# A change to a kernel

A Trainium2 kernel in raw Bass. Each change is traced through the code before it is run; then its result is given, and at the end why.

## The inputs

From the reference program:

~~~python
kernel_name = 'mk_lm_tower_d2_tok_ids256_r4_230e69'
~~~

The reference program's inputs, by name, type and shape:

~~~text
x: int32 [2, 1024]
L0_tok_W: float32 [50257, 64]
L0_attn_Wq: float32 [64, 64]
L0_attn_Wkv: float32 [128, 64]
L0_attn_Wproj: float32 [64, 64]
L0_attn_bproj: float32 [64]
L0_ffn_ln1_w: float32 [64]
L0_ffn_ln2_w: float32 [64]
L0_ffn_wq: float32 [64, 64]
L0_ffn_wk: float32 [32, 64]
L0_ffn_wv: float32 [32, 64]
L0_ffn_wo: float32 [64, 64]
L0_ffn_router_w: float32 [8, 64]
L0_ffn_w1: float32 [8, 170, 64]
L0_ffn_w2: float32 [8, 64, 170]
L0_ffn_w3: float32 [8, 170, 64]
L1_attn_u_w: float32 [192, 64]
L1_attn_u_b: float32 [192]
L1_attn_v_w: float32 [192, 64]
L1_attn_v_b: float32 [192]
L1_attn_o_w: float32 [64, 192]
L1_attn_o_b: float32 [64]
L1_attn_t_w: float32 [64, 64]
L1_attn_t_b: float32 [64]
L1_attn_pos_w: float32 [8, 1]
L1_attn_pos_b: float32 [8]
L1_attn_rpe_lw: float32 [3, 8, 8]
L1_attn_rpe_lb: float32 [3, 8]
L1_attn_out_w: float32 [192, 8]
L1_attn_out_b: float32 [192]
L1_ffn_weight: float32 [64, 64]
L1_ffn_bias: float32 [64]
~~~

## The kernel

This version passes the check below. Parts that the changes do not touch are left out, as marked.

~~~python
from contextlib import ExitStack
import numpy as np
import concourse.bass as bass
from concourse import mybir
F32 = mybir.dt.float32
F32R = mybir.dt.float32r
BF16 = mybir.dt.bfloat16
I32 = mybir.dt.int32
ALU = mybir.AluOpType
ACT = mybir.ActivationFunctionType
AXX = mybir.AxisListType.X
P = 128
B, N, C = 2, 1024, 64
NT = N // P
H1 = 8
NH, NKV, HD = 4, 2, 16
NE, HID = 8, 170
NPAIR = NE // 2
# ... lines 19 to 22 left out
L = N // 2
NB = N // L
NW = 3
STREAMS = 3
V_TILES = (0, 2, 1, 3, 4, 6, 5, 7)
STREAM_WINDOW = (1, 2, 0)
NU = L // 2 // P
NM = L // P
NK = L // P
CONSTANTS = {n: i + 1 for i, n in enumerate(("geo_zero", "geo_ones", "va1_ones", "va2_zero", "va2_ones", "wst_zero",
                                             "wpc_zero"))}
NORMS = {"var1": 1, "var2": 2, "msq2": 3, "var2b": 4, "var3": 5, "var3b": 6, "var4": 7,
         "std1": 1, "std2": 2, "rms2": 3, "rms2b": 4, "std3": 5, "rms3b": 6, "std4": 7}
EARLY_AF = 5
GR = R + 1
NEG = -1.0e30
NTERM = 6
Q_SLOTS = ((1, 4, 1), (4, 6, 1), (0, 1, 1))
K_SLOTS = ((0, 5, 2), (1, 6, 4), (3, 4, 1))
MROW = HD * NTERM
KROWS = MROW + 3
TOPK_OFF = float(NE)
SLICES = ((0, 4), (4, 6), (6, 8))
E_PART = 1027
LOW_CUTS = (1048, 1560, 2584)
LAG = 4
GSLOTS = LAG + 1
ALL_PAIRS = 4 * NPAIR
SUMMED = ALL_PAIRS - 2
DUOS = {(n, n3): None for n in range(ALL_PAIRS) for n3 in range(3)}
DUOS[4, 1], DUOS[5, 1] = 0, 1
for _d in range(2, ALL_PAIRS // 2 - 1):
    DUOS[2 * _d + 2, 1] = _d
DUOS[ALL_PAIRS - 1, 2] = ALL_PAIRS // 2 - 1
TOP_UNITS = [(0, 0, (0, 1, 2, 3)), (0, 1, (0, 1)), (0, 1, (2, 3)), (1, 1, (0, 1)), (1, 1, (2, 3)), (1, 0, (0, 1, 2, 3))]
def row_items(c, heads):
    items = []
    if c == 1:
        items += [(i, (hh,), 0, 512, 0) for i in range(4) for hh in heads]
# ... lines 62 to 66 left out
ROW_ITEMS = [row_items(c, heads) for _, c, heads in TOP_UNITS]
# ... lines 68 to 107 left out
WCOLS = {}
_at = 0
for _n, _w in (("q1", P), ("kv1", 2 * P), ("proj1", P), ("q2", P), ("q2r", P), ("k2", 64), ("k2r", 64), ("v2", 64),
               ("wo2", P), ("v3", 2 * D1), ("u3", 2 * D1), ("o3", 3 * P), ("t3", P), ("w4", P),
               ("bproj", P), ("ub", 2 * D1), ("vb", 2 * D1), ("ob", 1), ("tb", P), ("b4", P), ("ln2", P),
# ... lines 113 to 116 left out
RCOLS = {}
# ... lines 118 to 129 left out
NSPLIT = ECOLS["rt"][1]
def spread(v, dim, n):
    v = v.unsqueeze(dim)
    shape = list(v.shape)
    shape[dim] = n
    return v.broadcast_to(shape)
def build(nc, idx, emb, pe, wpack, rpack, epack, ident, bfc, rope, tm, tu, tk, out):
    with ExitStack() as ctx:
# ... lines 138 to 141 left out
        ps = ctx.enter_context(nc.psum_tensor("ps", [P, 8, 512], F32))
# ... lines 143 to 152 left out
        xc = sb("xc", [P, NT, B, C])
        sq = sb("sq", [P, NT, B, C])
        x1 = sb("x1", [P, NT, B, C])
        xT = sb("xT", [P, N])
        st = sb("st", [P, 12, NT * B])
        rw = sb("rw", [P, 8, NT * B * NE])
        def W(name, lo=0, hi=None):
            a, b = WCOLS[name]
            return w[:, a + lo:(b if hi is None else a + hi)]
# ... lines 162 to 164 left out
        def E(name, lo=0, hi=None):
# ... lines 166 to 175 left out
        def plan(region, *parts):
            at, views = 0, []
# ... lines 178 to 199 left out
        us, vs, osp, prd = plan(arena, ([NT, 384], F32), ([NT, 384], F32), ([NB * NK, 2, 384], F32), ([4, 2, 384], F32))
        _, yT3 = plan(arena, ([NT, 384], F32), ([NT, 3, P], F32))
# ... lines 202 to 205 left out
        tmp = sb("tmp", [P, N])
# ... lines 207 to 212 left out
        halves = sb("halves", [P, 8])
# ... lines 214 to 223 left out
        veo, vsum, y3, ssum = plan(share, ([2, NB, NU, 384], F32), ([2, NU, 384], F32), ([2, 384], F32), ([2, 2, 384], F32))
# ... lines 225 to 230 left out
        def S(name):
            if name not in names:
                names[name] = sem(name)
            return names[name]
        def mm(o, l, r, start=True, stop=True, **kw):
            return nc.tensor.matmul(o, l, r, start=start, stop=stop, **kw)
        block = ctx.enter_context(nc.Block())
        @block.sync
        def _(sp):
# ... lines 240 to 248 left out
            at = 3 * P + B * NPAIR * P
            for b in range(B):
                sp.dma_start(kst[MROW:KROWS, b * NKV:b * NKV + NKV].rearrange("p g t -> p (g t)").rearrange("p (n t) -> p n t", t=P),
                             spread(bfc[0:65:32, at:at + P], 1, NKV * N // P)).then_inc(ld_ones, 16)
            for a, (lo, hi) in enumerate(SLICES):
                sp.wait_ge(gathered[a], 16 * B * (hi - lo))
# ... lines 255 to 262 left out
            def stack_q(b, c, hh, done):
                at = 16 * (b * NH + hh)
                sp.dma_start(qst[0:MROW, c, b * NH + hh],
                             pieces_q[c][at:at + 16].rearrange("p n t -> p (n t)")).then_inc(S("stacks%d" % done), 16)
            def stack_k(b, c, g, done):
                at = 64 * c + 16 * (b * NKV + g)
                sp.dma_start(kst[0:MROW, b * NKV + g, c * 512:(c + 1) * 512],
                             pieces_k[at:at + 16].rearrange("p n t -> p (n t)")).then_inc(S("stacks%d" % done), 16)
# ... lines 271 to 299 left out
            for a in range(2):
                sp.wait_ge(S("final%d" % a), 1)
                sp.dma_start(out[:, a * 512:(a + 1) * 512],
                             sq[:, 4 * a:4 * a + 4].rearrange("p j b c -> p (j b c)")).then_inc(S("stored"), 16)
            sp.wait_ge(S("stored"), 32)
        @block.gpsimd
        def _(pool):
            def step(ins):
                chain[0] += 1
                ins.then_inc(pool_chain, 1)
                pool.wait_ge(pool_chain, chain[0])
# ... lines 311 to 322 left out
            nc.gpsimd.memset(halves[:], 0.5).then_inc(S("halves"), 1)
# ... lines 324 to 328 left out
            for a, (lo, hi) in enumerate(SLICES):
                pool.wait_ge(gathered[a], 16 * B * (hi - lo))
            pool.wait_ge(S("constants"), CONSTANTS["va2_ones"])
            def duplicate(n):
                pcs, (first, end, by), value = ((pieces_q0, Q_SLOTS[0], 1), (pieces_k, K_SLOTS[0], 2), (pieces_q1, Q_SLOTS[0], 5))[n]
                pool.wait_ge(S("rounded"), value)
                nc.gpsimd.tensor_copy(pcs[:, first + by:end:by], spread(pcs[:, first], 1, 2)).then_inc(S("copies"), 1)
            def split_low(lo, hi):
                nc.gpsimd.tensor_tensor(e_lo[:, lo:hi], e_raw[:, lo:hi], e_hi[:, lo:hi].bitcast(F32), ALU.subtract).then_inc(S("e_low"), 1)
# ... lines 338 to 352 left out
            pool.wait_ge(S("af_done"), 2 * NK + 2)
            split_low(LOW_CUTS[2], NSPLIT)
            def late_constants():
# ... lines 356 to 359 left out
                bias = W("ub", 0, 4 * D1).rearrange("p (x b c) -> p x b c", x=2, b=B)[0:96, :, 0]
                left = xc[0:96].rearrange("p j b c -> p (j b c)")[:, 0:2 * D1].rearrange("p (x c) -> p x c", x=2)
                pool.wait_ge(S("constants"), CONSTANTS["wpc_zero"])
                step(nc.gpsimd.tensor_copy(uvb[:], bias))
                step(nc.gpsimd.tensor_tensor(left, bias, uvb[:], ALU.subtract))
                step(nc.gpsimd.tensor_copy(uvb[32:64], left[32:64]))
                step(nc.gpsimd.tensor_copy(uvb[64:96], left[64:96]))
                step(nc.gpsimd.tensor_tensor(left[64:96], left[64:96], uvb[64:96], ALU.subtract))
                nc.gpsimd.tensor_copy(uvb[64:96], left[64:96]).then_inc(S("bias_pieces"), 1)
                pool.wait_ge(S("bias_pieces"), 1)
            def top_pieces(m):
# ... lines 371 to 380 left out
                step(nc.gpsimd.tensor_tensor(x, x, pcs[:, 0], ALU.subtract))
                step(nc.gpsimd.tensor_copy(pcs[:, 1], x))
                nc.gpsimd.tensor_tensor(pcs[:, 2], x, pcs[:, 1], ALU.subtract).then_inc(S("top_pieces"), 1)
# ... lines 384 to 414 left out
            for n in range(STREAMS * NK):
                kt, x = n // STREAMS, n % STREAMS
                pool.wait_ge(S("prd"), 2 * (n + 1))
                if x < 2:
                    dst = osp[:, (1 - x) * NK + kt]
                else:
                    dst = ssum[:, kt % 2]
                    if kt >= 2:
                        pool.wait_ge(S("spectra0"), kt - 1)
                        pool.wait_ge(S("spectra1"), kt - 1)
                p1, p2 = prd[:, 2 * (n % 2)], prd[:, 2 * (n % 2) + 1]
                nc.gpsimd.tensor_tensor(dst[:, 0], p1[:, 0], p1[:, 1], ALU.subtract).then_inc(S("part"), 1)
                nc.gpsimd.tensor_tensor(dst[:, 1], p2[:, 0], p2[:, 1], ALU.add).then_inc(S("part"), 1)
                if x == 2:
# ... lines 429 to 441 stand in the diff
        @block.tensor
        def _(pe):
            def transposes(src, banks, ready, done, values=(1, 2)):
                for j in range(NT):
                    if j % 4 == 0:
                        pe.wait_ge(ready, values[j // 4])
                    ins = nc.tensor.transpose(ps[:, banks + j // 4, (j % 4) * P:(j % 4 + 1) * P],
                                              src[:, j].rearrange("p b c -> p (b c)"), idt[:])
                    if j % 4 == 3:
                        ins.then_inc(done, 1)
            def projection(x, weights, banks, done):
                for j in range(NT):
                    if j % 4 == 0:
                        pe.wait_ge(S(x + ("_lo", "_hi")[j // 4]), 1)
                    ins = mm(ps[:, banks + j // 4, (j % 4) * P:(j % 4 + 1) * P], xT[:, j * P:(j + 1) * P], W(weights))
                    if j % 4 == 3:
                        ins.then_inc(done, 1)
            def keep_warm(n, bank):
                for _ in range(n):
                    mm(ps[:, bank], ident_b, bfc_s[:, 0:512])
            pe.wait_ge(ld_rp, 16)
            pe.wait_ge(ld_id, 16)
            for i in range(LAYERS + 1):
                pe.wait_ge(S("r_sq"), i + 1)
                mm(ps[:, 0, 0:2 * P], RP("ones"), rh[:, 1]).then_inc(S("r_ss"), 1)
                if i < LAYERS:
                    pe.wait_ge(S("r_act"), i + 1)
                    mm(ps[:, 1, 0:2 * P], RP("l%d" % i), rh[:, 3]).then_inc(S("r_lin"), 1)
                if i == LAYERS - 1:
                    pe.wait_ge(ld_bf, 16)
                    keep_warm(2, 7)
            transposes(sq, 2, S("n1"), S("T1"))
            pe.wait_ge(ld_w, 16)
            for c in range(2):
                pe.wait_ge(S(("xT1_lo", "xT1_hi")[c]), 1)
                mm(ps[:, 4 + c], W("q1"), xT[:, c * 512:(c + 1) * 512]).then_inc(S("q1"), 1)
            KVB = (0, 1, 2, 3)
            for j in range(NT):
                mm(ps[:, KVB[j // 2], (j % 2) * 256:(j % 2 + 1) * 256], xT[:, j * P:(j + 1) * P], W("kv1")).then_inc(S("kv1"), 1)
            keep_warm(6, 6)
# ... lines 482 to 485 left out
            for j in range(NT):
# ... lines 487 to 489 left out
                ins = mm(ps[:, 6, 0:P + 1], kf1[:, j].rearrange("p b c -> p (b c)"), va1[:, j, 0:P + 1],
# ... lines 491 to 494 left out
            for j in range(NT):
                ins = mm(ps[:, j // 2, (j % 2) * 256:(j % 2) * 256 + 144], qf1[:, j * P:(j + 1) * P], cbd[:])
                if j % 4 == 3:
                    ins.then_inc(S("nd1"), 1)
            keep_warm(4, 6)
            transposes(sq, 4, S("attn1"), S("T1b"))
# ... lines 501 to 503 left out
            for s in range(2):
                for q in range(NM):
                    ins = mm(ps[32 * q:32 * q + 32, 4 + s], geo[:, s, q, :], tm_s[:, s, q, :], tile_position=(0, 32 * q))
                ins.then_inc(S("gf"), 1)
            for q in range(NM):
                a = RCOLS["alt"][0] + 2 * q
                ins = mm(ps[32 * q:32 * q + 32, 6, 0:2], geo[:, 0, q, :], rp[:, a:a + 2], tile_position=(0, 32 * q))
# ... lines 511 to 523 left out
            def queries(c, banks):
                pe.wait_ge(S(("xT2_lo", "xT2_hi")[c]), 1)
                for x, name in enumerate(("q2", "q2r")):
                    mm(ps[:, banks + x], W(name), xT[:, c * 512:(c + 1) * 512]).then_inc(S("qk2"), 1)
# ... lines 528 to 561 left out
            def score_rows(m, n):
                b, c, _ = TOP_UNITS[m]
                i, heads, key0, wd, part = ROW_ITEMS[m][n]
# ... lines 565 to 574 left out
            def top_transpose(m):
# ... lines 576 to 578 left out
                mm(ps[0:n, bank, 0:P], mpc[:, m % 2, 0:n], ident_b).then_inc(S("ring"), 1)
            def score_cols(n):
                k, j = COL_STEPS[n]
                b, c, hp = COL_UNITS[k]
                if n == 0:
                    pe.wait_ge(S("af_done"), 2 * NK + 1)
# ... lines 585 to 687 left out
            def spread_weights(n):
# ... lines 689 to 694 left out
                mm(ps[:, 7], selw(b, pr), wst[:, hf * 512:(hf + 1) * 512]).then_inc(S("wbp"), 1)
# ... lines 696 to 741 left out
            for n, (t, pr) in enumerate(order):
# ... lines 743 to 749 left out
                if n == LAG - 1:
                    pe.wait_ge(S("wpc"), 3)
                    for j in range(NT):
                        ins = mm(ps[0:96, 6 + j // 4, (j % 4) * P:(j % 4 + 1) * P], wpc[:, j].rearrange("p q e -> p (q e)"), ident_b)
                    ins.then_inc(S("wT"), 1)
            last_experts_out()
            keep_warm(22, 6)
            transposes(x1, 2, S("n3"), S("T3"))
            def uv(n):
                tile = V_TILES[n] if n < NT else n - NT
                at = (tile // 4) * L + (1 - tile // 2 % 2) * (L // 2) + tile % 2 * P
                bank = 4 + 2 * (n % 2) if n < NT else 6
                for b in range(B):
                    mm(ps[:, bank + b, 0:D1], xT[64 * b:64 * b + 64, at:at + P],
                       W(("v3", "u3")[n // NT], b * D1, (b + 1) * D1)[64 * b:64 * b + 64],
                       start=True, stop=False, tile_position=(64 * b, 0), skip_group_check=True)
                for b in range(B):
                    ins = mm(ps[:, bank + b, 0:D1], one_rows, uvb[:, 1 - n // NT], start=False, stop=True, skip_group_check=True)
                ins.then_inc(S("uv"), 1)
            pe.wait_ge(S("bias_pieces"), 1)
            for n in range(NT):
                if n >= 2:
                    pe.wait_ge(S("uv_silu"), n - 1)
# ... lines 773 to 775 left out
            pe.wait_ge(S("uv_silu"), NT)
            uv(NT)
            pe.wait_ge(ld_u, 32)
            for n in range(STREAMS * NK):
                kt, x = n // STREAMS, n % STREAMS
# ... lines 781 to 784 left out
                for s in range(2):
                    for u in range(NU):
                        ins = mm(ps[:, 2 * (n % 3) + s, 0:384], tu_s[:, s, u, kt * P:(kt + 1) * P],
                                 vsum[:, s, u] if x == 2 else veo[:, s, x, u], start=(u == 0), stop=(u == NU - 1))
                ins.then_inc(S("spec"), 1)
                if 1 <= n < NT:
                    pe.wait_ge(S("uv_silu"), NT + n)
                    uv(NT + n)
            pe.wait_ge(ld_k, 32)
            def back_transposes(unit):
                if unit == 0:
                    pe.wait_ge(S("prd"), 2 * STREAMS * NK)
                for k in range(2):
                    n = 2 * unit + k
                    pe.wait_ge(S("y3"), n + 1)
                    if n >= 2:
                        pe.wait_ge(S("yT3"), n - 1)
                    for c in range(3):
                        ins = nc.tensor.transpose(ps[:, 4 + n % 2, c * P:(c + 1) * P],
                                                  y3[:, n % 2, c * P:(c + 1) * P], idt[:])
                    ins.then_inc(S("yTp"), 1)
            def output_projection(blk, k):
                n = 4 * blk + 2 * k
                pe.wait_ge(S("yT3"), n + 2)
                for c in range(3):
                    ins = mm(ps[:, 6 + blk, 2 * k * P:2 * k * P + 2 * P], W("o3", c * P, (c + 1) * P), yT3[:, n:n + 2, c, :],
# ... lines 811 to 817 stand in the diff
            def last_projection(a):
                pe.wait_ge(S("h_centred"), a + 1)
                for j in range(4):
                    ins = nc.tensor.transpose(ps[:, 2 + a, j * P:(j + 1) * P], xc[:, 4 * a + j].rearrange("p b c -> p (b c)"), idt[:])
                ins.then_inc(S("T4"), 1)
                pe.wait_ge(S("xT4"), a + 1)
                for j in range(4 * a, 4 * a + 4):
                    ins = mm(ps[:, 4 + a, (j % 4) * P:(j % 4 + 1) * P], xT[:, j * P:(j + 1) * P], W("w4"))
                ins.then_inc(S("o4"), 1)
            for unit in range(NB * NU):
                blk, u = unit // NU, unit % NU
                if unit < 2:
                    pe.wait_ge(S("prd"), 2 * (STREAMS * NK - 2 + unit))
                else:
                    pe.wait_ge(S("inv_read"), unit - 1)
                for kt in range(NK):
                    pe.wait_ge(S("spectra%d" % blk), kt + 1)
# ... lines 835 to 854 stand in the diff
            chain = [0]
            def step(ins):
                chain[0] += 1
                ins.then_inc(act_chain, 1)
                act.wait_ge(act_chain, chain[0])
            def evac(bank, done_wait, value, out_sem, scale=None):
                act.wait_ge(done_wait, value)
                if scale is None:
                    nc.scalar.copy(xT[:, 0:512], ps[:, bank]).then_inc(out_sem, 1)
                else:
                    nc.scalar.activation(xT[:, 0:512], ps[:, bank], ACT.Copy, scale=scale).then_inc(out_sem, 1)
            def squares(i, src):
                for a in range(2):
                    act.wait_ge(S("centred"), 2 * (i - 1 - (i > 2)) + a + 1)
                    nc.scalar.activation(sq[:, 4 * a:4 * a + 4], src[:, 4 * a:4 * a + 4], ACT.Square).then_inc(S("squared"), 1)
            loads = [0]
            def next_function(func):
                nc.scalar.activation(unused[:, loads[0]:loads[0] + 1], idt[0:1, 0:1], func)
                loads[0] += 1
            act.wait_ge(ld_id, 16)
            next_function(ACT.Sqrt)
            def first_squares(a):
                lo, hi = SLICES[a]
                act.wait_ge(S("first_centred"), a + 1)
                nc.scalar.activation(sq[:, lo:hi], xc[:, lo:hi], ACT.Square).then_inc(S("first_squared"), 1)
            act.wait_ge(ld_rp, 16)
            nc.scalar.activation(rh[:, 0], RP("lag"), ACT.Identity, scale=RP("pw"), bias=RP("pb")).then_inc(S("r_h"), 1)
            for i in range(LAYERS):
# ... lines 883 to 885 left out
                nc.scalar.activation(rh[:, 2], ps[:, 0, 0:2 * P], ACT.Sqrt, scale=1.0 / R).then_inc(S("r_rms"), 1)
# ... lines 887 to 894 left out
            nc.scalar.activation(st[:, 3], st[:, 2], ACT.Sqrt).then_inc(S("roots"), 1)
            act.wait_ge(S("r_ss"), LAYERS + 1)
            nc.scalar.activation(rh[:, 2], ps[:, 0, 0:2 * P], ACT.Sqrt, scale=1.0 / R).then_inc(S("r_rms"), 1)
            evac(2, S("T1"), 1, S("xT1_lo"))
            next_function(ACT.Exp)
            act.wait_ge(S("qmin"), 1)
            nc.scalar.activation(qf1[:], tmp[:], ACT.Exp).then_inc(S("qexp"), 1)
# ... lines 902 to 904 left out
            for a in range(2):
                act.wait_ge(S("kf1"), a + 1)
                nc.scalar.copy(va1[:, 4 * a:4 * a + 4, 0:P].rearrange("p j (b c) -> p j b c", b=B),
                               ps[:, 2 * a:2 * a + 2].rearrange("p a (g b k c) -> p (a g) b k c", g=2, b=B, k=2)[:, :, :, 1, :]).then_inc(S("va1"), 1)
            next_function(ACT.Sqrt)
            evac(4, S("T1b"), 1, S("xT1b_lo"))
            def squares_of(i, a):
                act.wait_ge(S("centred"), 2 * (i - 1 - (i > 2)) + a + 1)
                nc.scalar.activation(sq[:, 4 * a:4 * a + 4], xc[:, 4 * a:4 * a + 4], ACT.Square).then_inc(S("squared"), 1)
            squares_of(1, 0)
            for s in range(2):
                act.wait_ge(S("gf"), s + 1)
                nc.scalar.copy(gt[:, s], ps[:, 4 + s]).then_inc(S("gt_done"), 1)
            nc.scalar.copy(gt2[:, 1:P], ps[:, 4, 1:P]).then_inc(S("gt_done"), 1)
            act.wait_ge(S("gf"), 3)
            nc.scalar.copy(gt2[:, 0:1], ps[:, 6, 0:1]).then_inc(S("gt_done"), 1)
# ... lines 921 to 926 left out
            for n in range(EARLY_AF):
                af_copy(n, (2, 6, 4)[n % 3])
                if n == 0:
                    act.wait_ge(S("mean_squares"), NORMS["var2"])
                    nc.scalar.activation(st[:, 3], st[:, 2], ACT.Sqrt).then_inc(S("roots"), 1)
                if n == 1:
                    act.wait_ge(S("mean_squares"), NORMS["msq2"])
                    nc.scalar.activation(st[:, 6], st[:, 5], ACT.Sqrt).then_inc(S("roots"), 1)
            evac(2, S("T2"), 1, S("xT2_lo"), scale=W("ln1"))
            def piece(n, value, pcs, slots, part, src):
                first, end, by = slots[part]
                act.wait_ge(S(("rotated", "rest")[part]), value)
                dst = pcs[:, first:end:by] if part else pcs[:, first]
                nc.scalar.copy(dst, spread(src, 1, 2) if part else src).then_inc(S("rounded"), 1)
# ... lines 941 to 959 left out
            nc.scalar.copy(afx[:, 0], af[:, 0, 0]).then_inc(S("af_done"), 1)
            def y_copy(k):
# ... lines 962 to 965 left out
                nc.scalar.copy(yT[:, k % 4], ps[:, 7]).then_inc(S("yT"), 1)
# ... lines 967 to 983 left out
            next_function(ACT.Sqrt)
            for a in (1, 0):
                act.wait_ge(S("ring_read"), RING_ORDER.index(("o", a, 0)) + 1)
                nc.scalar.activation(sq[:, 4 * a:4 * a + 4], x1[:, 4 * a:4 * a + 4], ACT.Square).then_inc(S("squared"), 1)
            act.wait_ge(S("mean_squares"), NORMS["var2b"])
            nc.scalar.activation(st[:, 3], st[:, 2], ACT.Sqrt).then_inc(S("roots"), 1)
            next_function(ACT.Exp)
            for b in range(B):
                act.wait_ge(S("Te"), b + 1)
                nc.scalar.copy(xs[:, b, 0:512], ps[:, (0, 4)[b]]).then_inc(S("xs_lo"), 1)
            act.wait_ge(S("lmax"), 1)
            nc.scalar.activation(rw[:, 1], rw[:, 0], ACT.Exp).then_inc(S("lexp"), 1)
            next_function(ACT.Silu)
            for n in range(ALL_PAIRS):
                for n3 in range(3):
# ... lines 999 to 1002 left out
                    nc.scalar.activation(sil[:, m % 2], ps[:, m % 2], ACT.Silu).then_inc(S("silu"), 1)
                    if DUOS[n, n3] is not None:
                        for d in (2 * DUOS[n, n3], 2 * DUOS[n, n3] + 1):
# ... lines 1006 to 1008 left out
                            nc.scalar.copy(wb[:, d % 2], ps[:, 7]).then_inc(S("wb"), 1)
                if n == LAG - 1:
                    act.wait_ge(S("wT"), 1)
                    act.wait_ge(S("constants"), CONSTANTS["wst_zero"])
                    nc.scalar.copy(wst[0:96], ps[0:96, 6:8].rearrange("p a t -> p (a t)")).then_inc(S("wst"), 1)
            next_function(ACT.Sqrt)
            squares(3, xc)
            act.wait_ge(S("mean_squares"), NORMS["var3"])
            nc.scalar.activation(st[:, 3], st[:, 2], ACT.Sqrt).then_inc(S("roots"), 1)
            next_function(ACT.Silu)
            act.wait_ge(S("T3"), 1)
            nc.scalar.copy(xT[:, 0:L // 2], ps[:, 2, 0:L // 2][:, ::-1]).then_inc(S("xT3_lo"), 1)
            nc.scalar.copy(xT[:, L // 2:L], ps[:, 2, L // 2:L]).then_inc(S("xT3_lo"), 1)
            def y_columns(n):
                act.wait_ge(S("yTp"), n + 1)
                src = ps[:, 4 + n % 2, 0:384].rearrange("p (c t) -> p c t", c=3)
                nc.scalar.copy(yT3[:, n], src).then_inc(S("yT3"), 1)
            for n in range(2 * NT):
                act.wait_ge(S("uv"), n + 1)
                bank = 4 + 2 * (n % 2) if n < NT else 6
# ... lines 1029 to 1060 stand in the diff
            chain = [0]
            def step(ins):
                chain[0] += 1
                ins.then_inc(dve_chain, 1)
                dve.wait_ge(dve_chain, chain[0])
            def evac(bank, done_wait, value, out_sem, scale=None):
                dve.wait_ge(done_wait, value)
                if scale is None:
                    V.tensor_copy(xT[:, 512:N], ps[:, bank]).then_inc(out_sem, 1)
                else:
                    V.tensor_scalar(xT[:, 512:N], ps[:, bank], scale, None, ALU.mult).then_inc(out_sem, 1)
            def per_token(v):
                return spread(v, 2, C)
            def flat3(t):
# ... lines 1075 to 1077 left out
            def half3(t, a):
                return t[:, 4 * a:4 * a + 4].rearrange("p j b c -> p (j b) c")
# ... lines 1080 to 1083 left out
            def hst(k, a):
                return st[:, k, 8 * a:8 * a + 8]
            def square_sums(i, halves=(0, 1)):
                for n, a in enumerate(halves):
                    dve.wait_ge(S("squared"), 2 * (i - 1) + n + 1)
                    step(V.tensor_reduce(hst(1, a), half3(sq, a), AXX, ALU.add))
            def centre(i, var_sem, complete=None):
                for a in range(2):
                    if complete:
                        complete(a)
                    step(V.tensor_reduce(hst(0, a), half3(h, a), AXX, ALU.add))
                    V.scalar_tensor_tensor(out=half3(xc, a), in0=spread(hst(0, a), 2, C), scalar=-1.0 / C, in1=half3(h, a),
                                           op0=ALU.mult, op1=ALU.add).then_inc(S("centred"), 1)
                square_sums(i)
                V.tensor_scalar(st[:, 2], st[:, 1], 1.0 / C, 1e-5, ALU.mult, ALU.add).then_inc(var_sem, 1)
            def scale_rows(dst, src, k, done):
                for a in range(2):
                    V.tensor_tensor(half3(dst, a), half3(src, a), spread(hst(k, a), 2, C), ALU.mult).then_inc(done, 1)
# ... lines 1102 to 1106 left out
            def weigh(n):
# ... lines 1108 to 1111 left out
                V.tensor_tensor(zp_[:, n % 2], ps[:, 5 + n % 2], wb[:, n % 2], ALU.mult).then_inc(S("zpair"), 1)
            dve.wait_ge(ld_rp, 16)
            def square(i):
# ... lines 1115 to 1117 left out
                V.tensor_tensor(rh[:, 1], rh[:, 0], rh[:, 0], ALU.mult).then_inc(S("r_sq"), 1)
            def normalise(i):
# ... lines 1120 to 1122 left out
                V.scalar_tensor_tensor(out=rh[:, 3], in0=rh[:, 0], scalar=0.0, in1=rh[:, 2], op0=ALU.max,
                                       op1=ALU.mult).then_inc(S("r_act"), 1)
            def embed(a):
                lo, hi = SLICES[a]
                dve.wait_ge(gathered[a], 16 * B * (hi - lo))
                rows = lambda t: t[:, lo:hi].rearrange("p j b c -> p (j b) c")
# ... lines 1129 to 1131 left out
                V.scalar_tensor_tensor(out=rows(xc), in0=spread(total, 2, C), scalar=-1.0 / C, in1=rows(h),
                                       op0=ALU.mult, op1=ALU.add).then_inc(S("first_centred"), 1)
            def first_sums(a):
                lo, hi = SLICES[a]
# ... lines 1136 to 1150 left out
            V.tensor_scalar(st[:, 2], st[:, 1], 1.0 / C, 1e-5, ALU.mult, ALU.add).then_inc(S("mean_squares"), 1)
# ... lines 1152 to 1163 left out
            V.tensor_scalar(tmp[:], qps, 0.0, None, ALU.min).then_inc(S("qmin"), 1)
# ... lines 1165 to 1172 left out
            for a in range(2):
                g = slice(8 * a, 8 * a + 8)
                if a == 1:
                    V.scalar_tensor_tensor(out=rh[:, 3], in0=rh[:, 0], scalar=0.0, in1=rh[:, 2], op0=ALU.max,
                                           op1=ALU.mult).then_inc(S("r_act"), 1)
# ... lines 1178 to 1187 left out
            for d in range(NW):
# ... lines 1189 to 1191 left out
                V.tensor_tensor(geo[:, 1, :, d * GR:d * GR + R], plus, minus, ALU.subtract).then_inc(S("geo_done"), 1)
            dve.wait_ge(S("ctx1"), 1)
            dve.wait_ge(ld_w, 16)
            V.tensor_tensor(cbd[:, 0:P], ps[:, 6, 0:P], W("mask_c"), ALU.mult).then_inc(S("cbd"), 1)
            V.tensor_scalar(cbd[:, P:144], W("mask_k"), ps[:, 6, P:P + 1], None, ALU.mult).then_inc(S("cbd"), 1)
            nd = ps[:, 0:4].rearrange("p a (g x) -> p (a g) x", g=2)
            den = rw[:, 0].rearrange("p (j g) -> p j g", g=16)
            for a in range(2):
# ... lines 1200 to 1203 left out
                V.tensor_tensor(sq[:, js].rearrange("p j b (g d) -> p j (b g) d", d=8),
                                nd[:, js, 0:P].rearrange("p j (g d) -> p j g d", d=8),
                                spread(den[:, js], 3, 8), ALU.mult).then_inc(S("attn1"), 1)
# ... lines 1207 to 1214 left out
            V.tensor_scalar(st[:, 5], st[:, 5], 1.0 / C, 1e-6, ALU.mult, ALU.add).then_inc(S("mean_squares"), 1)
# ... lines 1216 to 1219 left out
            def split_experts(part):
                dve.wait_ge(ld_e, 32)
                at = slice(part * E_PART, min(NSPLIT, (part + 1) * E_PART))
                V.tensor_copy(e_hi[:, at], e_raw[:, at]).then_inc(S("e_high"), 1)
# ... lines 1224 to 1227 left out
            def turn(n, banks, dst, rest, tables):
                dve.wait_ge(S("qk2"), 2 * n + 1)
                V.tensor_tensor(dst, ps[:, banks], tables[0], ALU.mult).then_inc(S("rope_read"), 1)
                dve.wait_ge(S("qk2"), 2 * n + 2)
                V.tensor_tensor(rest, ps[:, banks + 1], tables[1], ALU.mult).then_inc(S("rope_read"), 1)
                dve.wait_ge(S("rope_read"), 2 * n + 2)
                V.tensor_tensor(dst, dst, rest, ALU.add).then_inc(S("rotated"), 1)
            def rest_of(value, x, pcs, slots, rest):
                dve.wait_ge(S("rounded"), value)
                V.tensor_tensor(rest, x, pcs[:, slots[0][0]], ALU.subtract).then_inc(S("rest"), 1)
            def last_piece(value, pcs, slots, rest, done):
                dve.wait_ge(S("rounded"), value)
                V.tensor_tensor(pcs[:, slots[2][0]], rest, pcs[:, slots[1][0]], ALU.subtract).then_inc(done, 1)
# ... lines 1241 to 1251 left out
            def reduce_rows(n, m, item):
                i, heads, _, wd, part = ROW_ITEMS[m][item]
                at = heads[0] - TOP_UNITS[m][2][0]
                src = ps[:, RING_BANKS[n % 3], 0:len(heads) * wd].rearrange("p (h t) -> p h t", t=wd)
                V.tensor_reduce(top_view(m, part)[:, at:at + len(heads), i], src, AXX, ALU.max, negate=True).then_inc(S("ring_read"), 1)
            def divide(n, b, c):
                y = ps[:, RING_BANKS[n % 3]].rearrange("p (j h d) -> p j h d", j=4, h=NH)
                at = 16 * (2 * b + c)
# ... lines 1260 to 1262 left out
                V.tensor_tensor(sq[:, 4 * c:4 * c + 4, b, :].rearrange("p j (h d) -> p j h d", d=HD), y[:, :, :, 0:HD],
                                spread(dn, 3, HD), ALU.mult).then_inc(S("ring_read"), 1)
            for n, (kind, x, y) in enumerate(RING_ORDER):
# ... lines 1266 to 1283 left out
                elif kind == "yT":
                    V.tensor_copy(xT[:, x * 512:(x + 1) * 512], ps[:, bank]).then_inc(S("ring_read"), 1)
# ... lines 1286 to 1288 left out
            V.tensor_scalar(st[:, 2], st[:, 1], 1.0 / C, 1e-6, ALU.mult, ALU.add).then_inc(S("mean_squares"), 1)
            dve.wait_ge(S("roots"), NORMS["rms2b"])
            step(V.reciprocal(st[:, 4], st[:, 3]))
            for a in range(2):
                step(V.tensor_tensor(half3(xc, a), half3(x1, a), spread(hst(4, a), 2, C), ALU.mult))
                step(V.tensor_tensor(halfj(xc, a), halfj(xc, a), spread(W("ln2"), 1, 4), ALU.mult))
                hi, lo = (fhl[:, 4 * a:4 * a + 4, :, q, :].rearrange("p j b c -> p (j b) c") for q in range(2))
                V.tensor_copy(hi.bitcast(F32R), half3(xc, a)).then_inc(S("fhl"), 1)
                dve.wait_ge(S("fhl"), 2 * a + 1)
                V.tensor_tensor(lo, half3(xc, a), hi, ALU.subtract).then_inc(S("fhl"), 1)
            for b in range(B):
                dve.wait_ge(S("Te"), 3 + b)
                V.tensor_copy(xs[:, b, 512:N], ps[:, (1, 5)[b]]).then_inc(S("xs_hi"), 1)
# ... lines 1302 to 1308 left out
            V.tensor_tensor(g3(0), lg, each(st[:, 5]), ALU.subtract).then_inc(S("lmax"), 1)
            gates = [0]
            def gate():
# ... lines 1312 to 1317 left out
                V.tensor_tensor(gh[:, n % GSLOTS, n3], ps[:, 2 + m % 3], sil[:, m % 2], ALU.mult).then_inc(S("gated"), 1)
# ... lines 1319 to 1323 left out
            for k in range(2):
                probs = g3(2 + k)
                step(V.tensor_reduce(st[:, 7 + k], probs, AXX, ALU.max))
                step(V.tensor_tensor(g3(4), probs, each(st[:, 7 + k]), ALU.is_equal))
                gate()
                step(V.scalar_tensor_tensor(out=g3(4), in0=g3(4), scalar=-TOPK_OFF, in1=eidx, op0=ALU.mult, op1=ALU.add))
                step(V.tensor_reduce(st[:, 9], g3(4), AXX, ALU.min))
                gate()
                step(V.tensor_tensor(g3(5 + k), enum, each(st[:, 9]), ALU.is_equal))
                if k == 0:
                    step(V.scalar_tensor_tensor(out=g3(3), in0=g3(5), scalar=-2.0, in1=g3(2), op0=ALU.mult, op1=ALU.add))
                    gate()
            step(V.tensor_tensor(st[:, 7], st[:, 7], st[:, 8], ALU.add))
            step(V.tensor_scalar(st[:, 7], st[:, 7], 1e-9, None, ALU.add))
            gate()
            step(V.reciprocal(st[:, 7], st[:, 7]))
            step(V.tensor_tensor(g3(5), g3(5), g3(6), ALU.add))
            gate()
            step(V.tensor_tensor(g3(5), g3(5), g3(2), ALU.mult))
            step(V.tensor_tensor(g3(7), g3(5), each(st[:, 7]), ALU.mult))
# ... lines 1344 to 1349 left out
            step(V.tensor_tensor(r16, w16, pieces_w[0], ALU.subtract))
# ... lines 1351 to 1353 left out
            V.tensor_tensor(pieces_w[2], r16, pieces_w[1], ALU.subtract).then_inc(S("wpc"), 1)
# ... lines 1355 to 1363 left out
            step(V.reciprocal(st[:, 4], st[:, 3]))
            scale_rows(x1, xc, 4, S("n3"))
            dve.wait_ge(S("T3"), 2)
            V.tensor_copy(xT[:, L:L + L // 2], ps[:, 3, 0:L // 2][:, ::-1]).then_inc(S("xT3_hi"), 1)
            V.tensor_copy(xT[:, L + L // 2:N], ps[:, 3, L // 2:L]).then_inc(S("xT3_hi"), 1)
            for i in range(NB):
                for u in range(NU):
                    dve.wait_ge(S("uv_silu"), 4 * i + 2 * u + 2)
                    a, b = vs[:, 4 * i + u], vs[:, 4 * i + NU + u]
                    V.tensor_tensor(veo[:, 0, i, u], a, b, ALU.add).then_inc(S("folded"), 1)
                    V.tensor_tensor(veo[:, 1, i, u], a, b, ALU.subtract).then_inc(S("folded"), 1)
            dve.wait_ge(S("folded"), 4 * NB)
            for s in range(2):
                V.tensor_tensor(vsum[:, s], veo[:, s, 0], veo[:, s, 1], ALU.add).then_inc(S("folded"), 1)
            def spectra(kt):
                dve.wait_ge(S("part"), 2 * STREAMS * (kt + 1))
                V.tensor_tensor(osp[:, kt], osp[:, kt], ssum[:, kt % 2], ALU.add).then_inc(S("spectra0"), 1)
            dve.wait_ge(S("af_done"), 2 * NK + 2)
            for n in range(STREAMS * NK):
                kt, x = n // STREAMS, n % STREAMS
                d = STREAM_WINDOW[x]
                dve.wait_ge(S("spec"), n + 1)
                pcs = ps[:, 2 * (n % 3):2 * (n % 3) + 2, 0:384].rearrange("p s (b c) -> p s b c", b=B)
                if n >= 2:
                    dve.wait_ge(S("part"), 2 * (n - 1))
                own, cross = (prd[:, 2 * (n % 2) + y].rearrange("p s (b c) -> p s b c", b=B) for y in range(2))
                sc = (afx[:] if kt == 0 else af[:, kt])[:, :, d]
                V.tensor_tensor(own, pcs, spread(af[:, kt, ::-1, d], 2, B), ALU.mult).then_inc(S("prd"), 1)
                V.tensor_tensor(cross, pcs, spread(sc, 2, B), ALU.mult).then_inc(S("prd"), 1)
                if x == 0 and kt >= 1:
                    spectra(kt - 1)
# ... lines 1395 to 1420 stand in the diff
                                ALU.add).then_inc(S("t3_sum"), 1)
            def branch_squares(a):
                dve.wait_ge(S("t3_squared"), a + 1)
                V.tensor_reduce(hst(1, a), half3(sq, a), AXX, ALU.add).then_inc(S("t3_mean"), 1)
            def branch_scale(a):
                dve.wait_ge(S("t3_root"), a + 1)
                step(V.tensor_scalar(hst(3, a), hst(3, a), float(D1) ** -0.5, 1e-8, ALU.mult, ALU.add))
                step(V.reciprocal(hst(4, a), hst(3, a)))
                V.tensor_tensor(half3(xc, a), half3(xc, a), spread(hst(4, a), 2, C), ALU.mult).then_inc(S("t3_scaled"), 1)
# ... lines 1430 to 1465 stand in the diff
            V.tensor_tensor(half2(sq, 1), half2(xc, 1), half2(x1, 1), ALU.add).then_inc(S("final1"), 1)
def positions():
    pos = np.arange(N, dtype=np.float32)[:, None]
    d = np.arange(C)
    inv = np.power(np.float32(10000.0), -((d - d % 2).astype(np.float32) / np.float32(C))).astype(np.float32)
    ang = (pos * inv).astype(np.float32).astype(np.float64)
    pe = np.where(d % 2 == 0, np.sin(ang), np.cos(ang)).astype(np.float32)
    return np.ascontiguousarray(pe.reshape(NT, P, C).transpose(1, 0, 2))
def rope_tables():
    inv = (1.0 / 10000.0 ** (np.arange(0, HD, 2, dtype=np.float32) / HD)).astype(np.float32)
    f = np.outer(np.arange(N, dtype=np.float32), inv).astype(np.float32)
    emb = np.concatenate([f, f], -1)
    sign = np.where(np.arange(HD) < HD // 2, -1.0, 1.0).astype(np.float32)
    t = np.stack([np.tile(np.cos(emb).T, (P // HD, 1)), np.tile((np.sin(emb) * sign).T, (P // HD, 1))], 1)
    return np.ascontiguousarray(t.astype(np.float32))
def fourier_tables():
# ... lines 1482 to 1494 left out
    return (lay(tm, NM), lay(tu, NU), lay(tk, NK),
            alt.reshape(NM, P, 2).transpose(1, 0, 2).reshape(P, -1).astype(np.float32))
def kernel(**inputs):
# ... lines 1498 to 1509 left out
    turned = lambda m: m.reshape(-1, HD, C)[:, rot].reshape(-1, C)
    wp = np.zeros((P, WTOT), f32)
    def put(name, m):
        lo, hi = WCOLS[name]
        wp[:m.shape[0], lo:hi] = m.reshape(m.shape[0], -1)
# ... lines 1515 to 1526 left out
    o3 = twice(a["L1_attn_o_w"].T).reshape(3, P, P).transpose(1, 0, 2)
    put("o3", o3.reshape(P, -1))
# ... lines 1529 to 1533 left out
    put("ob", np.tile(a["L1_attn_o_b"], 2)[:, None])
# ... lines 1535 to 1545 left out
    def rput(name, m):
        lo, hi = RCOLS[name]
# ... lines 1548 to 1612 left out
~~~

## The check

Each version is built for the chip and then run in the instruction-level simulator with its race detector on. The run must end, and the outputs must be finite and agree with the reference within bounds. A version can fail by a data race, a semaphore race, a deadlock, NaN or inf, wrong values, a read of memory that it has not written, or a refusal by the build. The simulator fills memory that was never written with NaN and refuses most reads of bytes that still belong to an earlier tile.

## Change 1, to the kernel above

~~~diff
--- before.py
+++ after.py
@@ -429,13 +429,18 @@
                     pool.wait_ge(S("part"), 2 * (n + 1))
                     nc.gpsimd.tensor_tensor(osp[:, NK + kt], osp[:, NK + kt], dst, ALU.add).then_inc(S("spectra1"), 1)
             pool.wait_ge(S("halves"), 1)
-            for a in range(2):
-                pool.wait_ge(S("t3_mean"), a + 1)
-                nc.gpsimd.tensor_tensor(st[:, 3, 8 * a:8 * a + 8], st[:, 1, 8 * a:8 * a + 8], halves[:], ALU.pow).then_inc(S("t3_root"), 1)
+            pool.wait_ge(S("t3_mean"), 1)
+            nc.gpsimd.tensor_tensor(st[:, 3, 0:8], st[:, 1, 0:8], halves[:], ALU.pow).then_inc(S("t3_root"), 1)
             rows = lambda t, a: t[:, 4 * a:4 * a + 4].rearrange("p j b c -> p j (b c)")
-            for a in range(2):
-                pool.wait_ge(S("h_new"), a + 1)
+            def biased(a):
                 nc.gpsimd.tensor_tensor(rows(x1, a), rows(h, a), spread(W("b4"), 1, 4), ALU.add).then_inc(S("h_biased"), 1)
+            pool.wait_ge(S("h_new"), 1)
+            pool.wait_ge(S("t3_sum"), 2)
+            biased(0)
+            pool.wait_ge(S("h_var"), 1)
+            nc.gpsimd.tensor_tensor(st[:, 3, 0:8], st[:, 2, 0:8], halves[:], ALU.pow).then_inc(S("h_root"), 1)
+            pool.wait_ge(S("h_centred"), 2)
+            biased(1)
             pool.wait_ge(S("w4_scaled"), 1)
             pool.wait_ge(S("h_biased"), 1)
             nc.gpsimd.tensor_tensor(rows(sq, 0), rows(xc, 0), rows(x1, 0), ALU.add).then_inc(S("final0"), 1)
@@ -811,7 +816,7 @@
                              start=(c == 0), stop=(c == 2))
                 ins.then_inc(S("o3"), 1)
             def residual_projection(a):
-                pe.wait_ge(S("d3"), 2 * (a + 1))
+                pe.wait_ge(S("d3"), 4 * (a + 1))
                 for j in range(4):
                     ins = mm(ps[:, a, j * P:(j + 1) * P], tmp[:, (4 * a + j) * P:(4 * a + j + 1) * P], W("t3"))
                 ins.then_inc(S("t3"), 1)
@@ -835,20 +840,21 @@
                     for s in range(2):
                         ins = mm(ps[:, 2 * (unit % 2) + s, 0:384], tk_s[:, s, kt, u * P:(u + 1) * P],
                                  osp[:, blk * NK + kt, s], start=(kt == 0), stop=(kt == NK - 1))
+                    if unit and kt == (NK - 2 if unit < 3 else 0):
+                        back_transposes(unit - 1)
+                    if unit == 3 and kt == 1:
+                        residual_projection(0)
                 ins.then_inc(S("inv"), 1)
-                if unit >= 1:
-                    back_transposes(unit - 1)
-            pe.wait_ge(S("uv_silu"), 2 * NT)
-            output_projection(0, 0)
-            output_projection(0, 1)
+                if unit == 2:
+                    pe.wait_ge(S("uv_silu"), 2 * NT)
+                    output_projection(0, 0)
+                    output_projection(0, 1)
+            output_projection(1, 0)
             back_transposes(NB * NU - 1)
-            output_projection(1, 0)
-            residual_projection(0)
             output_projection(1, 1)
             residual_projection(1)
-            keep_warm(24, 7)
             last_projection(0)
-            keep_warm(4, 7)
+            keep_warm(10, 7)
             last_projection(1)
         @block.scalar
         def _(act):
@@ -1029,32 +1035,42 @@
                 dst = vs[:, V_TILES[n]] if n < NT else us[:, n - NT]
                 nc.scalar.activation(dst.rearrange("p (b c) -> p b c", b=B), ps[:, bank:bank + 2, 0:D1],
                                      ACT.Silu).then_inc(S("uv_silu"), 1)
+            part = lambda t, a: t[:, 4 * a:4 * a + 4]
+            def branch_square(a):
+                act.wait_ge(S("t3_sum"), a + 1)
+                nc.scalar.activation(part(sq, a), part(xc, a), ACT.Square).then_inc(S("t3_squared"), 1)
+            def branch_silu(a):
+                act.wait_ge(S("t3_scaled"), a + 1)
+                nc.scalar.activation(part(xc, a), part(xc, a), ACT.Silu).then_inc(S("t3_silu"), 1)
+            def last_square(a):
+                act.wait_ge(S("h_centred"), a + 1)
+                nc.scalar.activation(part(sq, a), part(xc, a), ACT.Square).then_inc(S("h_squared"), 1)
             for unit in range(NB * NU):
+                if unit >= 1:
+                    y_columns(2 * unit - 2)
+                    y_columns(2 * unit - 1)
+                if unit == 3:
+                    branch_square(0)
                 act.wait_ge(S("inv"), unit + 1)
                 if unit >= 1:
                     act.wait_ge(S("inv_read"), unit)
-                nc.scalar.copy(tmp[:, 0:384], ps[:, 2 * (unit % 2), 0:384]).then_inc(S("inv_even"), 1)
-                for k in range(2):
-                    if unit >= 1:
-                        y_columns(2 * (unit - 1) + k)
-            for n in range(2 * NB * NU - 2, 2 * NB * NU):
-                y_columns(n)
-            part = lambda t, a: t[:, 4 * a:4 * a + 4]
-            for a in range(2):
-                act.wait_ge(S("t3_sum"), a + 1)
-                nc.scalar.activation(part(sq, a), part(xc, a), ACT.Square).then_inc(S("t3_squared"), 1)
-            for a in range(2):
-                act.wait_ge(S("t3_scaled"), a + 1)
-                nc.scalar.activation(part(xc, a), part(xc, a), ACT.Silu).then_inc(S("t3_silu"), 1)
+                nc.scalar.copy(tmp[:, 512:896], ps[:, 2 * (unit % 2), 0:384]).then_inc(S("inv_even"), 1)
+            y_columns(2 * NB * NU - 2)
+            y_columns(2 * NB * NU - 1)
+            branch_silu(0)
             next_function(ACT.Sqrt)
-            for a in range(2):
-                act.wait_ge(S("h_centred"), a + 1)
-                nc.scalar.activation(part(sq, a), part(xc, a), ACT.Square).then_inc(S("h_squared"), 1)
-                act.wait_ge(S("T4"), a + 1)
-                nc.scalar.copy(xT[:, 512 * a:512 * a + 512], ps[:, 2 + a]).then_inc(S("xT4"), 1)
-            for a in range(2):
-                act.wait_ge(S("h_var"), a + 1)
-                nc.scalar.activation(st[:, 3, 8 * a:8 * a + 8], st[:, 2, 8 * a:8 * a + 8], ACT.Sqrt).then_inc(S("h_std"), 1)
+            last_square(0)
+            branch_square(1)
+            act.wait_ge(S("t3_mean"), 2)
+            nc.scalar.activation(st[:, 3, 8:16], st[:, 1, 8:16], ACT.Sqrt).then_inc(S("t3_root"), 1)
+            next_function(ACT.Silu)
+            branch_silu(1)
+            next_function(ACT.Sqrt)
+            last_square(1)
+            act.wait_ge(S("T4"), 2)
+            nc.scalar.copy(xT[:, 512:N], ps[:, 3]).then_inc(S("xT4"), 1)
+            act.wait_ge(S("h_var"), 2)
+            nc.scalar.activation(st[:, 3, 8:16], st[:, 2, 8:16], ACT.Sqrt).then_inc(S("h_std"), 1)
         @block.vector
         def _(dve):
             V = nc.vector
@@ -1395,26 +1411,26 @@
             spectra(NK - 1)
             step(V.tensor_tensor(flat2(h), flat2(h), flat2(x1), ALU.add))
             dve.wait_ge(S("uv_silu"), 2 * NT)
-            for unit in range(NB * NU):
+            def inverse_rows(unit):
                 dve.wait_ge(S("inv_even"), unit + 1)
                 odd = ps[:, 1 + 2 * (unit % 2), 0:384]
                 if unit >= 1:
                     dve.wait_ge(S("yTp"), 2 * unit)
-                step(V.tensor_tensor(y3[:, 0], tmp[:, 0:384], odd, ALU.add))
-                V.tensor_tensor(y3[:, 1], tmp[:, 0:384], odd, ALU.subtract).then_inc(S("inv_read"), 1)
+                at = 4 * (unit // NU) + unit % NU
+                step(V.tensor_tensor(y3[:, 0], tmp[:, 512:896], odd, ALU.add))
+                V.tensor_tensor(y3[:, 0], y3[:, 0], us[:, at], ALU.mult).then_inc(S("y3"), 1)
+                V.tensor_tensor(y3[:, 1], tmp[:, 512:896], odd, ALU.subtract).then_inc(S("inv_read"), 1)
                 dve.wait_ge(S("inv_read"), unit + 1)
-                at = 4 * (unit // NU) + unit % NU
-                V.tensor_tensor(y3[:, 0], y3[:, 0], us[:, at], ALU.mult).then_inc(S("y3"), 1)
                 V.tensor_tensor(y3[:, 1], y3[:, 1], us[:, at + NU], ALU.mult).then_inc(S("y3"), 1)
-            def residual(a):
+            def residual(a, u):
                 lo, mid, hi = 512 * a, 512 * a + 2 * P, 512 * a + 4 * P
-                tiles = lambda v: v.rearrange("p (k t) -> p k t", t=P)
-                o3 = tiles(ps[:, 6 + a])
-                dve.wait_ge(S("o3"), 2 * (a + 1))
-                V.scalar_tensor_tensor(out=tiles(tmp[:, lo:mid][:, ::-1]), in0=tiles(xT[:, lo:mid]), scalar=W("ob"),
-                                       in1=o3[:, 1::2], op0=ALU.subtract, op1=ALU.subtract).then_inc(S("d3"), 1)
-                V.scalar_tensor_tensor(out=tiles(tmp[:, mid:hi]), in0=tiles(xT[:, mid:hi]), scalar=W("ob"),
-                                       in1=o3[:, 0::2], op0=ALU.subtract, op1=ALU.subtract).then_inc(S("d3"), 1)
+                at = slice(u * P, (u + 1) * P)
+                o3 = ps[:, 6 + a].rearrange("p (k t) -> p k t", t=P)
+                dve.wait_ge(S("o3"), 2 * a + u + 1)
+                V.scalar_tensor_tensor(out=tmp[:, lo:mid][:, ::-1][:, at], in0=xT[:, lo:mid][:, at], scalar=W("ob"),
+                                       in1=o3[:, 2 * u + 1], op0=ALU.subtract, op1=ALU.subtract).then_inc(S("d3"), 1)
+                V.scalar_tensor_tensor(out=tmp[:, mid:hi][:, at], in0=xT[:, mid:hi][:, at], scalar=W("ob"),
+                                       in1=o3[:, 2 * u], op0=ALU.subtract, op1=ALU.subtract).then_inc(S("d3"), 1)
             def branch_sum(a):
                 dve.wait_ge(S("t3"), a + 1)
                 V.tensor_tensor(halfj(xc, a), ps[:, a].rearrange("p (j x) -> p j x", j=4), spread(W("tb"), 1, 4),
@@ -1430,36 +1446,46 @@
             def add_branch(a):
                 dve.wait_ge(S("t3_silu"), a + 1)
                 V.tensor_tensor(half2(h, a), half2(h, a), half2(xc, a), ALU.add).then_inc(S("h_new"), 1)
-            def centre_last(a):
-                dve.wait_ge(S("h_new"), a + 1)
-                step(V.tensor_reduce(hst(0, a), half3(h, a), AXX, ALU.add))
-                V.scalar_tensor_tensor(out=half3(xc, a), in0=spread(hst(0, a), 2, C), scalar=-1.0 / C, in1=half3(h, a),
-                                       op0=ALU.mult, op1=ALU.add).then_inc(S("h_centred"), 1)
             def last_variance(a):
                 dve.wait_ge(S("h_squared"), a + 1)
                 step(V.tensor_reduce(hst(1, a), half3(sq, a), AXX, ALU.add))
                 V.tensor_scalar(hst(2, a), hst(1, a), 1.0 / C, 1e-5, ALU.mult, ALU.add).then_inc(S("h_var"), 1)
             def last_scale(a):
-                dve.wait_ge(S("h_std"), a + 1)
+                dve.wait_ge(S(("h_root", "h_std")[a]), 1)
                 step(V.reciprocal(hst(4, a), hst(3, a)))
                 dve.wait_ge(S("o4"), a + 1)
                 V.tensor_tensor(half3(xc, a), ps[:, 4 + a].rearrange("p (g c) -> p g c", c=C), spread(hst(4, a), 2, C),
                                 ALU.mult).then_inc(S("w4_scaled"), 1)
-            residual(0)
+            def centre_sum(a):
+                dve.wait_ge(S("h_new"), a + 1)
+                step(V.tensor_reduce(hst(0, a), half3(h, a), AXX, ALU.add))
+            def centre_last(a):
+                V.scalar_tensor_tensor(out=half3(xc, a), in0=spread(hst(0, a), 2, C), scalar=-1.0 / C, in1=half3(h, a),
+                                       op0=ALU.mult, op1=ALU.add).then_inc(S("h_centred"), 1)
+            for unit in range(3):
+                inverse_rows(unit)
+            residual(0, 0)
+            residual(0, 1)
             branch_sum(0)
-            residual(1)
             branch_squares(0)
+            inverse_rows(3)
+            branch_scale(0)
+            residual(1, 0)
+            add_branch(0)
+            residual(1, 1)
+            centre_sum(0)
+            centre_last(0)
             branch_sum(1)
+            dve.wait_ge(S("T4"), 1)
+            V.tensor_copy(xT[:, 0:512], ps[:, 2]).then_inc(S("xT4"), 1)
             branch_squares(1)
-            branch_scale(0)
-            add_branch(0)
             branch_scale(1)
-            centre_last(0)
+            last_variance(0)
             add_branch(1)
+            centre_sum(1)
             centre_last(1)
-            last_variance(0)
+            last_scale(0)
             last_variance(1)
-            last_scale(0)
             last_scale(1)
             dve.wait_ge(S("w4_scaled"), 2)
             dve.wait_ge(S("h_biased"), 2)
~~~

### Trace

1. Hunks in order.
- Pool tail: `t3_root` pow only for half 0; new pow st[:,3,0:8] from st[:,2,0:8] on `h_root`; `biased(a)` gated by h_new/t3_sum and h_centred.
- PE `residual_projection`: wait d3 becomes 4(a+1).
- PE inverse loop: `back_transposes(unit-1)` (banks 4/5) and `residual_projection(0)` (bank 0) move inside the kt loop; output projections (banks 6/7) reordered; one keep_warm removed, one resized.
- ACT tail: staging moves to tmp[:,512:896]; `y_columns` moves before the copy; half 1 `t3_root` by Sqrt; T4 copy and `h_std` only for half 1.
- DVE: `inverse_rows(unit)` reordered, `residual(a,u)` split by u (tmp, xT, banks 6/7, d3).
- DVE tail: new call order, new xT[:,0:512] copy from bank 2 on `xT4`, `last_scale(0)` waits `h_root`.

2. Constants: L=512, NB=2, NU=2, NK=4, NT=8; units 0..3, banks 2(unit%2), +1.

3. PE order. Unit 0: inv=1. Unit 1, kt=2: bt(0) needs y3 1,2; inv=2. Unit 2 waits inv_read≥1; kt=2: bt(1) needs y3 3,4 and yT3≥1,2; inv=3; op(0,0), op(0,1) need yT3≥2,4, o3=1,2. Unit 3 waits inv_read≥2; kt=0: bt(2) needs y3 5,6, yT3≥3,4; kt=1: rp(0) needs d3≥4; inv=4. Then op(1,0) yT3≥6, bt(3), op(1,1) yT3≥8, rp(1) d3≥8.

4. Is there a cycle? ACT: copy0 (inv 1); y0,y1 (yTp 1,2); copy1 (inv 2, inv_read 1); y2,y3; copy2 (inv 3); y4,y5; branch_square(0) (t3_sum 1); copy3 (inv 4, inv_read 3). DVE: ir(0..2) need inv_even 1..3, yTp 2,4; residual(0,0),(0,1) need o3 1,2, giving d3=4; branch_sum(0) needs t3=1 from rp(0); branch_squares(0); ir(3) needs inv_even 4, yTp 6. bt(2) needs ir(2), which needs copy2, which needs inv=3, issued earlier on PE. rp(0) needs o3=2, also earlier. After that: y6,y7 need bt(3), which needs ir(3); branch_scale(0) needs the pool's root; residual(1,0) o3=3; add_branch(0) needs branch_silu(0), after y7; residual(1,1) o3=4 needs yT3 8. last_projection(0) needs h_centred 1, then xT4 1 from DVE after branch_sum(1), whose t3=2 precedes it on PE. Each wait points backwards; no cycle.

5. Accumulation groups interleaved: unit 3 accumulates in banks 2,3 while bt(2) writes 4,5 and rp(0) writes bank 0. Units 1,2 interleave only banks 4,5. The Trainium skill, "PSUM — Partial Sum Buffer", limits the clearing by `first_mm` to the bank written, so the open groups keep their bits.

6. rp(0) overwrites bank 0, last read by copy2. d3≥4 follows ir(2) on DVE, which waited inv_even≥3. Bank 1 for rp(1): ir(2) read it, and `dve.wait_ge(S("inv_read"), 3)` precedes the d3 increments. Both closed. T4 into bank 2: h_centred 1 follows ir(3)'s inv_even≥4 wait. Banks 4,5 for o4: y6,y7 read them; op(1,1) waited yT3≥8.

7. ACT reads bank 2(unit%2) while DVE reads the odd bank: different banks. Banks 4,5 are first written by bt(0) after `prd` ≥ 24. Banks 6,7 by op(0,·) and op(1,·) after uv_silu ≥ 16. keep_warm(10,7) follows rp(1)'s d3≥8, so bank 7 has been read.

8. tmp. Staging is 512:896, residual(0,·) writes 0:512, so copy3 does not clash. residual(1,0) writes tmp[512:768] reversed [0:128] = columns 640..767 and 768..895; ir(3) read them, completed through `step` and the inv_read≥4 wait. Copy n waits inv_read≥n; the add reading tmp was stepped before the subtract. u=0,1 together cover lo:hi, with o3 index 2u+1, 2u matching the former `1::2`, `0::2`.

9. residual(0,0) reads bank 6 at o3≥1 while op(0,1) may still write ps[:,6,256:512]. Is that ordered? `dve.wait_ge(S("o3"), 2 * a + u + 1)` is 1 for a=0,u=0. op(0,0) and op(0,1) are issued back to back after inv=3; op(0,1) waits only yT3≥4, already met since y2,y3 precede copy2 on ACT. residual(0,0) comes after ir(2), whose waits are inv_even≥3 (inv=3, before both projections) and yTp≥4 (bt(1), before them). Nothing DVE has waited on follows op(0,1). So the DVE read of columns 0:256 and the PE write of columns 256:512 of bank 6, all 128 partitions, are unordered. The Trainium skill, "PSUM — Partial Sum Buffer", states that two engines on one bank and quadrant collide even at disjoint columns. The old wait `2 * (a + 1)` covered the whole bank. This is a bank conflict hazard.

10. Same for a=1: residual(1,0) waits o3≥3 and reads bank 7; op(1,1) writes bank 7 columns 256:512 after yT3≥8. Chain to op(1,1): y7←bt(3)←y3 8←ir(3), which precedes residual(1,0); no d3 wait stands before op(1,1). residual(1,0) runs after branch_scale(0), concurrently with bt(3), y6, y7, op(1,1). Unordered again.

11. y3 WAR: ir(unit) waits yTp≥2·unit; the mult follows the stepped add. y3 increments stay in order on DVE only.

12. st[:,3,0:8]: pool's second pow waits h_var≥1, after branch_scale(0)'s stepped reads. st[:,3,8:16]: ACT Sqrt waits t3_mean≥2; final Sqrt waits h_var≥2, after branch_scale(1). `t3_root` now has two incrementers: pool's 1 is awaited by branch_scale(0), and ACT's comes after t3_mean 2, later on DVE; ordered. `xT4`: DVE's increment, then ACT's after T4≥2, which PE issues after waiting xT4≥1; ordered.

13. xT[:,0:512] copy: residual(0,·) read it on DVE earlier, with steps between. ACT's xT[:,512:N] write waits T4≥2, behind rp(1)'s d3≥8; last_projection(0) reads only 0:512.

14. x1: biased(0) waits h_new≥1; the earlier x1 read `step(h + x1)` is complete. biased(1) waits h_centred≥2, after h_new≥2. sq: last_square(0) after h_centred 1, behind branch_squares(0), whose completion passes through t3_mean→t3_root. last_square(1) after h_centred 2, behind branch_scale(1). final0 writes sq half 0 after w4_scaled≥1, behind last_variance(0)'s step.

15. xc half 0: last_scale(0) writes after o4≥1 (past T4) and h_root (past h_squared 1). Half 1: branch_silu(1) waits t3_scaled 2; centre_last(1) follows h_new≥2. Sqrt and pow 0.5 give the same value within table error. All new operands are legal: pool touches SBUF only, DVE copy has one PSUM input.

16. Weighing. No deadlock, semaphore race, or value fault was found. The one open hazard is steps 9 and 10: a DVE read of bank 6 or 7 with no edge to the PE write of the other half of that bank. The bytes are disjoint, so values could stay right, but the check counts PSUM bank conflicts as races. The forecast is a data race on bank 6 at residual(0,0), with bank 7 at residual(1,0) behind it.

Verdict before the run: it fails with a data race (chance of passing: 35 in 100).

### Result

The version failed with a data race.

~~~text
PsumBankConflict: PSUM bank conflict (core 0): DVE READ(ps) and the earlier PE WRITE(ps) both use PSUM bank 6, partitions 0-31, and nothing orders them: the earlier instruction is PE instruction #1115 and engine DVE is only synchronized with PE instructions through #1112.
Prior Instruction I-2080 :  PE Matmult out=[dt.float32@ps_set+3328:[[4096, 128], [1, 256]]] in=[dt.float32@arena_set+4096:[[16384, 128], [384, 2], [1, 128]], dt.float32@w_set+2112:[[4178, 128], [1, 128]]] start_tensor_calc=False stop_tensor_calc=True tile_size=(128, 128) tile_position=(0, 0)  update:S[o3]++1
Current Instruction I-3512 : DVE TensorScalarPtr wait:S[o3]>=1 out=[dt.float32@tmp_set+255:[[1024, 128], [-1, 128]]] in=[dt.float32@xT_set:[[1024, 128], [1, 128]], dt.float32@w_set+3392:[[4178, 128], [1, 1]], dt.float32@ps_set+3200:[[4096, 128], [1, 128]]] op0=AluOpType.subtract reverse0=False op1=AluOpType.subtract reverse1=False apply_transpose=False is_tensor_scalar_addr=False is_scalar_tensor_tensor=True is_tensor_tensor_scan=False negate_second_output=False  update:S[d3]++1
~~~

## Trying a fix

Steps 9 and 10 found it. The DVE read in I-3512 waits only `o3` >= 1, while I-2080, PE instruction #1115, writes the other half of bank 6. The wait must again count both projections of the half, 2 for bank 6 and 4 for bank 7.

~~~diff
--- before.py
+++ after.py
@@ -1427,5 +1427,5 @@
                 at = slice(u * P, (u + 1) * P)
                 o3 = ps[:, 6 + a].rearrange("p (k t) -> p k t", t=P)
-                dve.wait_ge(S("o3"), 2 * a + u + 1)
+                dve.wait_ge(S("o3"), 2 * (a + 1))
                 V.scalar_tensor_tensor(out=tmp[:, lo:mid][:, ::-1][:, at], in0=xT[:, lo:mid][:, at], scalar=W("ob"),
                                        in1=o3[:, 2 * u + 1], op0=ALU.subtract, op1=ALU.subtract).then_inc(S("d3"), 1)
~~~

Both reads of a bank now follow both of its projections. The new risk is a deadlock at `residual(1, 0)`, which needs `o3` at 4. That needs `yT3` at 8, hence `y3` at 8 from `inverse_rows(3)`, which stands earlier on DVE; the scalar engine reaches its last column copies before `branch_silu(0)`. No cycle appears. The later tail, never reached by the failed run, is the remaining risk. Chance of passing: 86 in 100.

The patched version passed the check.

The run confirms that with both waits at `2 * (a + 1)` the check passes, deadlock and tail included; no chip ran it. Each value was not tested alone. The patch cures the fault on bank 6 and the like one on bank 7, and gives up the early start of `residual(a, 0)`. The cause's "must again count both projections" is too strong: another bank for `output_projection(1, 1)` would also separate bank 7's pair.

## Why change 1 failed

The rule comes from the Trainium skill, "PSUM — Partial Sum Buffer": two engines in one bank and quadrant collide even at disjoint columns. Before the change, the wait of `2 * (a + 1)` protected these reads, since it covered every projection into the bank. On a chip, an overlap would raise `PSUM_COLLISION` and mostly corrupt the read, by that page (not run).

The trace in hindsight. Step 9 decided it, and it holds. One clause of step 10 is false as written: a `d3` wait does stand before `output_projection(1, 1)` on PE, the `d3` ≥ 4 of `residual_projection(0)`; it does not cover `residual(1, 0)`, so the step's conclusion holds. Its second fault, on bank 7, was not reached by the first run; the patched version does not have it, since `residual(1, 0)` now waits for `o3` at 4. Step 16 is right that the check counts the conflict, as the message shows, but its remark that values could stay right because the bytes are disjoint does not hold for a chip: by the same page, a collision at disjoint columns also mostly corrupts the read. Step 9 did not rest on left-out lines.

To carry over. When a reader of a PSUM bank is split to start after a partial producer count, list every matmul that may still write that bank in a quadrant the reader touches, at any columns. Check that the wait value covers it, that another wait orders it before or after the read, or that it goes to another bank or quadrant.
